# A change to a kernel

A Trainium2 kernel in raw Bass. Each change is traced through the code before it is run; then its result is given, and at the end why.

## The inputs

From the reference program:

~~~python
kernel_name = 'mk_macaron_d1_jaxref_r8_122c66'
~~~

The reference program's inputs, by name, type and shape:

~~~text
L0_attn_x: float32 [4, 512, 512]
L0_attn_Wq: float32 [512, 4096]
L0_attn_Wk: float32 [512, 1024]
L0_attn_Wv: float32 [512, 1024]
L0_attn_Wo: float32 [4096, 512]
L0_attn_bo: float32 [512]
L0_ffn_Wq: float32 [64, 512]
L0_ffn_Wr: float32 [48, 64]
L0_ffn_aux_keys: float32 [128, 64]
L0_ffn_aux_values: float32 [128, 512]
L0_ffn_Wvd: float32 [32, 512]
L0_ffn_Wvu: float32 [512, 32]
L0_ffn_Wu1: float32 [128, 512]
L0_ffn_bu1: float32 [128]
L0_ffn_Wu2: float32 [1, 128]
L0_ffn_bu2: float32 [1]
L0_ffn_gate_w1: float32 []
L0_ffn_gate_bias: float32 []
L0_ffn_log_rel: float32 [128]
~~~

## The kernel

This version passes the check below. Parts that the changes do not touch are left out, as marked.

~~~python
from contextlib import ExitStack
import concourse.bass as bass
from concourse import mybir
ALU = mybir.AluOpType
ACT = mybir.ActivationFunctionType
F32 = mybir.dt.float32
BF16 = mybir.dt.bfloat16
F16 = mybir.dt.float16
AX_X = mybir.AxisListType.X
P = 128
B, T, C = 4, 512, 512
NT = B * T // P
TB = T // P
CC = C // P
G, HG, D = 8, 4, 128
SCALE = float(D) ** -0.5
BOT, RDIM, NSLOT, VB = 64, 48, 128, 32
EPS = 1e-5
TAU_LOW, TAU_HIGH, EARLY_EXIT = 0.5, 2.0, 0.05
PSCALE = 1024.0
MASKED = 1e30
# ... lines 22 to 28 stand in the diff
def macaron_kernel(nc: bass.Bass, x, wqkv, wo, bo, cosq, sinq, cosk, sink,
                   f_wq, f_wr, f_wrT, f_keyT, f_valT, f_wvdT, f_wvuT, f_wu1T, f_bu1, f_wu2T,
                   f_bu2, f_gw, f_gb, f_lr, out):
    ctx = ExitStack()
    with ctx:
        def sb(name, shape, dt):
            return ctx.enter_context(nc.sbuf_tensor(name, shape, dt))
        def pb(name, shape, dt):
            return ctx.enter_context(nc.psum_tensor(name, shape, dt))
        def sem(name):
            return ctx.enter_context(nc.semaphore(name))
        X = sb("X", [P, NT, C], F32)
# ... lines 41 to 44 left out
        wraw = sb("wraw", [P, NPC, CC, D], F32)
        wh = sb("wh", [P, NPC, CC, D], BF16)
        wl = sb("wl", [P, NPC, CC, D], F16)
        woraw = sb("woraw", [P, HG, C], F32)
        woh = sb("woh", [P, HG, C], BF16)
        wol = sb("wol", [P, HG, C], F16)
        kTh, kTl = sb("kTh", [P, 2, T], BF16), sb("kTl", [P, 2, T], F16)
        vh, vl = sb("vh", [P, 2, TB, D], BF16), sb("vl", [P, 2, TB, D], F16)
# ... lines 53 to 61 stand in the diff
        bob = sb("bob", [P, C], F32)
# ... lines 63 to 69 stand in the diff
        fvalT, fwvdT = sb("fvalT", [P, CC, NSLOT], F32), sb("fwvdT", [P, CC, VB], F32)
        fwvuT = sb("fwvuT", [VB, C], F32)
        fwu1T = sb("fwu1T", [P, CC, P], F32)
        bu1, wu2T = sb("bu1", [P, 1], F32), sb("wu2T", [P, 1], F32)
        bu2, gw, gb = sb("bu2", [P, 1], F32), sb("gw", [P, 1], F32), sb("gb", [P, 1], F32)
# ... lines 75 to 79 left out
        v2h, v2l = sb("v2h", [P, C], BF16), sb("v2l", [P, C], F16)
        uh, ul = sb("uh", [P, CC, P], BF16), sb("ul", [P, CC, P], F16)
        gT = t2
        lv, lsum = sb("lv", [P, NT], F32), sb("lsum", [P, 1], F32)
        gt, gt2, gt3, gate = (sb(n, [P, NT], F32) for n in ("gt", "gt2", "gt3", "gate"))
        rsc = t1[:, 0, :].rearrange("p (t n) -> p t n", t=TB)
        mr = t1[:, 1:3, :].rearrange("p m (t n) -> p m t n", t=TB)
        asc = p[:, :, :].rearrange("p m n -> p (m n)")[:, 0:B * T].rearrange("p (t n) -> p t n", t=NT)
# ... lines 88 to 95 stand in the diff
        PV = pb("PV", [P, T], F32)
        SCf = SC[:, :, :].rearrange("p b n -> p (b n)")
# ... lines 98 to 105 stand in the diff
        fs_pe, fs_ev = sem("fs_pe"), sem("fs_ev")
        fs_hi, fs_lo = sem("fs_hi"), sem("fs_lo")
        ln_m = sem("ln_m")
        ln_v, ln_sd = sem("ln_v"), sem("ln_sd")
        ln_h, ln_t = sem("ln_h"), sem("ln_t")
        ln_hi, ln_lo = sem("ln_hi"), sem("ln_lo")
        bo_add = sem("bo_add")
        u_ps, u_g, u_l = sem("u_ps"), sem("u_g"), sem("u_l")
        g_lv, g_sum, g_ps = sem("g_lv"), sem("g_sum"), sem("g_ps")
        g_ex, g_exd = sem("g_ex"), sem("g_exd")
        r_sc, r_use = sem("r_sc"), sem("r_use")
        r_pen, r_am = sem("r_pen"), sem("r_am")
        r_mn, r_e = sem("r_mn"), sem("r_e")
        r_t, r_hi, r_lo = sem("r_t"), sem("r_hi"), sem("r_lo")
        r_aux, r_gs = sem("r_aux"), sem("r_gs")
        r_xd = sem("r_xd")
        r_xa, r_xp = sem("r_xa"), sem("r_xp")
        x_ab, x_up = sem("x_ab"), sem("x_up")
        w_hi, w_lo = sem("w_hi"), sem("w_lo")
        wo_hi, wo_lo = sem("wo_hi"), sem("wo_lo")
        s_q, s_k, s_v, s_o = sem("s_q"), sem("s_k"), sem("s_v"), sem("s_o")
# ... lines 127 to 136 stand in the diff
            return (TR if i < 2 else PJ)[:, i % 2, :]
        def score_bank(c, j):
# ... lines 139 to 154 stand in the diff
                a_, b_ = tasks_of(n_, h_)
                ALL += a_ + b_
        ALL += EPILOGUE
        BEFORE, last_of = {}, {}
        for t_ in ALL:
# ... lines 160 to 168 stand in the diff
            if kind == "V":
                return v_lo, n + 1
            return o_add, 4 * n + idx + 1
        def rep(g, first, last):
            return 0 if first else (G - 1 if last else 3)
# ... lines 174 to 180 left out
        def _(sp):
# ... lines 182 to 186 left out
                  (bu2[:, :], f_bu2.to_broadcast([P, 1])), (gw[:, :], f_gw.to_broadcast([P, 1])),
                  (gb[:, :], f_gb.to_broadcast([P, 1])), (lrb[:, :], f_lr.to_broadcast([P, NSLOT]))]
            assert len(fl) == NFL
            for dst, src in fl:
                sp.dma_start(dst, src).then_inc(ld_f, 16)
# ... lines 192 to 206 stand in the diff
                sp.dma_start(out_v[:, 4 * i:4 * i + 4, :], X[:, 4 * i:4 * i + 4, :]).then_inc(st_out, 16)
            sp.wait_ge(st_out, 64)
        @block.gpsimd
        def _(pool):
            nc.gpsimd.memset(ident[:, :], 0.0)
            nc.gpsimd.memset(maskw[:, :], 0.0)
# ... lines 213 to 218 left out
            def ffn(f):
                for c in range(4):
                    pool.wait_ge(r_pen, 4 * f + c + 1)
                    a4 = asc[:, 4 * c:4 * c + 4, :]
                    nc.gpsimd.tensor_tensor(a4, a4, mr[:, c % 2, :, :], ALU.add).then_inc(r_am, 1)
                for n in range(1, NT, 2):
                    pool.wait_ge(r_xa, 8 * f + n // 2 + 1)
                    nc.gpsimd.tensor_tensor(X[:, n, :], X[:, n, :], hbuf[:, n // 2 % 2, :],
                                            ALU.add).then_inc(r_xp, 1)
            ffn(0)
            pool.wait_ge(ld_t, 80)
            for n in range(NT):
                pool.wait_ge(ln_h, NT + n + 1)
                nc.gpsimd.tensor_tensor(X[:, n, :], X[:, n, :], bob[:, :], ALU.add).then_inc(bo_add, 1)
            def w_low(g, k):
                pool.wait_ge(w_hi, NPC * g + k + 1)
                nc.gpsimd.tensor_tensor(wl[:, k, :, :], wraw[:, k, :, :], wh[:, k, :, :],
                                        ALU.subtract).then_inc(w_lo, 1)
            def rope(kind, n, idx, n0, par):
                r = rope_index(kind, n, idx, n0)
                j = rope_index(kind, n0, idx, n0) % NROPE
                pool.wait_ge(rope_mul, r + 1)
                nc.gpsimd.tensor_tensor(t1[:, j, :], t1[:, j, :], t2[:, j, :], ALU.add).then_inc(rope_sum, 1)
                pool.wait_ge(rope_hi, r + 1)
                hi, lo = (qTh[:, idx, :], qTl[:, idx, :]) if kind == "Q" else (kTh[:, par, :], kTl[:, par, :])
                nc.gpsimd.tensor_tensor(lo, t1[:, j, :], hi, ALU.subtract).then_inc(rope_lo, 1)
            for k in range(NPC):
                w_low(0, k)
            for kind, n, idx, _ in PROLOGUE:
                if kind in "QK":
                    rope(kind, n, idx, n, n % 2)
            def body(g, first, last):
                g0 = rep(g, first, last)
# ... lines 252 to 258 stand in the diff
                                                        ALU.subtract).then_inc(wo_lo, 1)
                        qs, rest = tasks_of(n0, h)
                        for kind, m0, idx, _ in qs + rest:
                            if kind in "QK":
                                rope(kind, n + (m0 - n0), idx, m0, m0 % 2)
                        if not last:
                            for k in SPLIT_AT.get((b, h), []):
# ... lines 266 to 269 left out
        def _(act):
# ... lines 271 to 273 left out
            nc.scalar.copy(uh[:, :, :], fwu1T[:, :, :]).then_inc(fs_hi, 1)
            for c in range(CC):
                act.wait_ge(fs_pe, 5 + c)
                nc.scalar.copy(ah[:, c, :], PJ[:, c % 2, 0:2 * NSLOT]).then_inc(fs_hi, 1)
            act.wait_ge(fs_pe, 9)
            nc.scalar.copy(v2h[:, :], PV[:, :]).then_inc(fs_hi, 1)
# ... lines 280 to 289 left out
            def ffn(f):
                k = 2 * f
                def gelu(c):
# ... lines 293 to 295 left out
                    nc.scalar.activation(gT[:, c % 2, :], PJ[:, 0, :], ACT.Gelu_apprx_tanh,
                                         bias=bu1[:, 0:1]).then_inc(u_g, 1)
                roots(k)
                for c in range(4):
                    for n in range(4 * c, 4 * c + 4):
                        act.wait_ge(ln_t, NT * k + n + 1)
                        nc.scalar.copy(XTh[:, :, n * P:(n + 1) * P],
                                       TR[:, n % 2, :].rearrange("p (c t) -> p c t", c=CC)).then_inc(ln_hi, 1)
                        if n == 0:
                            act.wait_ge(x_ab, f + 1)
                        nc.scalar.activation(X[:, n, :], X[:, n, :], ACT.Identity, bias=xb[:, n:n + 1],
                                             scale=xa[:, n:n + 1]).then_inc(x_up, 1)
# ... lines 308 to 311 left out
                nc.scalar.activation(lv[:, :], gt[:, :], ACT.Ln, bias=1.0).then_inc(g_lv, 1)
                def exps(c):
                    act.wait_ge(r_mn, 4 * f + c + 1)
                    for n in range(4 * c, 4 * c + 4):
                        ins = nc.scalar.activation(asc[:, n, :], asc[:, n, :], ACT.Exp, bias=mnr[:, n:n + 1],
                                                   scale=-1.0, accum_out=sm[:, n:n + 1])
                    ins.then_inc(r_e, 1)
                exps(0)
                exps(1)
                for j in range(2):
                    act.wait_ge(g_ex, 2 * f + j + 1)
                    nc.scalar.activation(gt2[:, :], gt[:, :], ACT.Exp, scale=-1.0).then_inc(g_exd, 1)
                def turned(c):
                    act.wait_ge(r_t, 4 * f + c + 1)
                    nc.scalar.copy(eTh[:, c % 2, :], TR[:, c % 2, :]).then_inc(r_hi, 1)
                turned(0)
                for c in range(4):
# ... lines 329 to 332 left out
                    for n in (4 * c + 1, 4 * c + 3):
                        act.wait_ge(r_aux, NT * f + n + 1)
                        act.wait_ge(r_gs, 4 * f + c + 1)
                        if n >= 5:
                            act.wait_ge(r_xp, 8 * f + n // 2 - 1)
                        nc.scalar.activation(hbuf[:, n // 2 % 2, :], PJ[:, 0, :], ACT.Copy,
                                             scale=gs[:, n:n + 1]).then_inc(r_xa, 1)
# ... lines 340 to 349 stand in the diff
                act.wait_ge(rope_sum, r + 1)
                hi = qTh[:, idx, :] if kind == "Q" else kTh[:, par, :]
                nc.scalar.copy(hi, t1[:, j, :]).then_inc(rope_hi, 1)
# ... lines 353 to 366 stand in the diff
                if kind in "QK":
                    rope(kind, n, idx, n, n % 2)
                if kind == "V":
                    value_hi(n, n, bank)
            def body(g, first, last):
                g0 = rep(g, first, last)
                for b in range(B):
# ... lines 374 to 408 stand in the diff
                            for k in SPLIT_AT.get((b, h), []):
                                pc = PIECES[k]
# ... lines 411 to 420 stand in the diff
        def _(dve):
            chain = [0]
            def link(ins):
                chain[0] += 1
# ... lines 425 to 433 left out
            nc.vector.tensor_copy(rk[:, :], PV[0:RDIM, 0:NSLOT]).then_inc(fs_ev, 1)
            dve.wait_ge(fs_pe, 2)
            nc.vector.tensor_copy(rmat[:, :], TR[0:BOT, 0, 0:NSLOT]).then_inc(fs_ev, 1)
# ... lines 437 to 439 left out
            nc.vector.tensor_tensor(ul[:, :, :], fwu1T[:, :, :], uh[:, :, :], ALU.subtract).then_inc(fs_lo, 1)
            for c in range(CC):
                dve.wait_ge(fs_hi, c + 2)
                nc.vector.tensor_tensor(al[:, c, :], PJ[:, c % 2, 0:2 * NSLOT], ah[:, c, :],
                                        ALU.subtract).then_inc(fs_lo, 1)
            dve.wait_ge(fs_hi, 6)
            nc.vector.tensor_tensor(v2l[:, :], PV[:, :], v2h[:, :], ALU.subtract).then_inc(fs_lo, 1)
# ... lines 447 to 458 left out
            def layernorm(k):
                statistics(k)
                def normal(n, i):
                    xt = X[:, bass.ds(n, 1), :].rearrange("p a c -> p (a c)")
                    nc.vector.tensor_scalar(hbuf[:, i, :], xt, mv[:, bass.ds(n, 1), 0], rstd[:, bass.ds(n, 1)],
                                            ALU.subtract, ALU.mult).then_inc(ln_h, 1)
                def low(m, i):
                    dve.wait_ge(ln_hi, NT * k + 4 * m + i + 1)
                    cols = bass.ds(m * 4 * P + i * P, P)
                    nc.vector.tensor_tensor(XTl[:, :, cols], turn_bank(i).rearrange("p (c t) -> p c t", c=CC),
                                            XTh[:, :, cols], ALU.subtract).then_inc(ln_lo, 1)
# ... lines 470 to 478 left out
            def ffn(f):
# ... lines 480 to 482 left out
                nc.vector.scalar_tensor_tensor(out=xb[:, :], in0=mv[:, :, 0], scalar=-0.5, in1=rstd[:, :],
                                               op0=ALU.mult, op1=ALU.mult).then_inc(x_ab, 1)
                def normal(n):
                    nc.vector.tensor_scalar(hbuf[:, n % 2, :], X[:, n, :], mv[:, n, 0:1], rstd[:, n:n + 1],
                                            ALU.subtract, ALU.mult).then_inc(ln_h, 1)
                def route(c, step):
                    a4 = asc[:, 4 * c:4 * c + 4, :]
                    if step < 2:
                        bank = score_bank(c, step).rearrange("p (t n) -> p t n", t=2)
# ... lines 492 to 496 left out
                        nc.vector.scalar_tensor_tensor(out=a4[:, ts, :], in0=bank[:, :, NSLOT:2 * NSLOT],
                                                       scalar=-BOT ** -0.5, in1=lr2, op0=ALU.mult,
                                                       op1=ALU.subtract).then_inc(r_use, 1)
# ... lines 500 to 504 left out
                    if step == 3:
# ... lines 506 to 510 left out
                        nc.vector.tensor_scalar(mr[:, c % 2, :, :], mr[:, c % 2, :, :], 0.99 * SELECTED, MASKED,
                                                ALU.is_gt, ALU.mult).then_inc(r_pen, 1)
                def minima(c):
                    dve.wait_ge(r_am, 4 * f + c + 1)
                    nc.vector.tensor_reduce(mnr[:, 4 * c:4 * c + 4], asc[:, 4 * c:4 * c + 4, :], AX_X,
                                            ALU.min).then_inc(r_mn, 1)
                normal(0)
                for c in range(6):
                    for i in range(4):
# ... lines 520 to 524 left out
                        if n < NT:
                            dve.wait_ge(ln_hi, NT * k + n + 1)
                            nc.vector.tensor_tensor(XTl[:, :, n * P:(n + 1) * P],
                                                    TR[:, n % 2, :].rearrange("p (c t) -> p c t", c=CC),
                                                    XTh[:, :, n * P:(n + 1) * P], ALU.subtract).then_inc(ln_lo, 1)
                    if c == 0:
                        link(nc.vector.reciprocal(gt2[:, :], ve[:, :]))
                        nc.vector.tensor_tensor(gt[:, :], mv[:, :, 1], gt2[:, :], ALU.mult).then_inc(g_lv, 1)
# ... lines 533 to 559 left out
                def low(c):
# ... lines 561 to 563 left out
                    nc.vector.tensor_tensor(gs[:, c4], sm[:, c4], gate[:, c4], ALU.mult).then_inc(r_gs, 1)
                    dve.wait_ge(r_hi, 4 * f + c + 1)
                    nc.vector.tensor_tensor(eTl[:, c % 2, :], TR[:, c % 2, :], eTh[:, c % 2, :],
                                            ALU.subtract).then_inc(r_lo, 1)
# ... lines 568 to 574 left out
                for c in range(4):
# ... lines 576 to 579 left out
                    for n in (4 * c, 4 * c + 2):
                        dve.wait_ge(r_aux, NT * f + n + 1)
                        nc.vector.scalar_tensor_tensor(out=X[:, n, :], in0=SC[:, 2, :], scalar=gs[:, n:n + 1],
                                                       in1=X[:, n, :], op0=ALU.mult, op1=ALU.add).then_inc(r_xd, 1)
# ... lines 584 to 593 left out
            def rope(kind, n, idx, n0, bank):
                r = rope_index(kind, n, idx, n0)
                r0 = rope_index(kind, n0, idx, n0)
                j, (c_, s_) = r0 % NROPE, ((cq, sq) if kind == "Q" else (ck, sk))
                if kind == "Q":
                    dve.wait_ge(s_q, 4 * n + idx + 1)
                else:
                    dve.wait_ge(s_k, n + 1)
# ... lines 602 to 623 stand in the diff
                                               in1=oTh[:, b % 2, h, :], op0=ALU.mult,
                                               op1=ALU.subtract).then_inc(o_lo, 1)
            for kind, n, idx, bank in PROLOGUE:
                if kind in "QK":
# ... lines 628 to 670 stand in the diff
                                rope(kind, m, idx, m0, bank)
                            if kind == "V":
                                value_lo(m, m0, bank)
                            if kind == "O":
                                project_add(m, idx, m0 % B, bank)
                                if m0 >= (G - 1) * B:
                                    dve.wait_ge(o_add, 4 * m + idx + 1)
# ... lines 678 to 685 stand in the diff
                dve.wait_ge(o_add, 4 * n + idx + 1)
                moments(TB * (n % B) + idx)
            dve.wait_ge(o_add, 4 * G * B)
            ffn(1)
        @block.tensor
        def _(pe):
            mm = nc.tensor.matmul
            def mm3(out_, lh, ll, rh, rl, start, stop):
                mm(out_, lh, rh, start=start, stop=False)
                mm(out_, lh, rl, start=False, stop=False)
                return mm(out_, ll, rh, start=False, stop=stop)
            pe.wait_ge(ld_f, 16 * NFL)
            mm(PV[0:RDIM, 0:NSLOT], fwrT[:, :], fkeyT[:, :], start=True, stop=True).then_inc(fs_pe, 1)
            pe.wait_ge(fs_ev, 1)
            mm(TR[0:BOT, 0, 0:NSLOT], fwr[:, :], rk[:, :], start=True, stop=True).then_inc(fs_pe, 1)
# ... lines 701 to 711 left out
            mm(PV[:, :], u1T[:, :], fwvuT[:, :], start=True, stop=True).then_inc(fs_pe, 1)
            pe.wait_ge(cst, 1)
            def layernorm(k):
                with pe.Fori(0, NT // 4) as m:
                    for i in range(4):
                        pe.wait_ge(ln_h, NT * k + 4 * m + i + 1)
                        pe.wait_ge(ln_lo, NT * k + 4 * m + i - 3)
# ... lines 719 to 722 left out
            def ffn(f):
                k = 2 * f
                if f:
                    pe.wait_ge(o_add, 4 * G * B)
# ... lines 727 to 740 left out
                def score(c, i):
# ... lines 742 to 744 left out
                    bank = score_bank(c, i // 2)[:, (i % 2) * 2 * NSLOT:(i % 2 + 1) * 2 * NSLOT]
# ... lines 746 to 751 left out
                for c in range(5):
                    for i in range(4):
                        n = 4 * c + i
                        if c < 4:
                            pe.wait_ge(ln_h, NT * k + n + 1)
                            if n >= 2:
                                pe.wait_ge(ln_lo, NT * k + n - 1)
# ... lines 759 to 762 left out
                        if c and i == 0:
                            if c == 1:
                                pe.wait_ge(fs_lo, 6)
                            pe.wait_ge(ln_lo, NT * k + 4 * c)
# ... lines 767 to 773 left out
                mm(PV[:, NT:NT + 1], ones[:, :], lsum[:, :], start=True, stop=True).then_inc(g_ps, 1)
                def turn(c):
                    pe.wait_ge(r_e, 4 * f + c + 1)
                    for i in range(TB):
                        ins = nc.tensor.transpose(TR[:, c % 2, i * P:(i + 1) * P], asc[:, 4 * c + i, :], ident[:, :])
                    ins.then_inc(r_t, 1)
# ... lines 780 to 793 left out
            def proj(kind, n, idx, n0, bank):
# ... lines 795 to 797 left out
                if before:
                    bk, bn, bi, _ = before
                    pe.wait_ge(*consumed(bk, n + (bn - n0), bi, bn))
                if kind in "QKV":
                    k = PIECES.index(kind + (str(idx) if kind == "Q" else ""))
                    return b, k
                return b, None
# ... lines 805 to 811 stand in the diff
                        ins = mm3(out_, wh[:, k, c, :], wl[:, k, c, :], XTh[:, c, xs], XTl[:, c, xs],
                                  c == 0, c == CC - 1)
                    ins.then_inc(s_q if kind == "Q" else s_k, 1)
                elif kind == "V":
                    pe.wait_ge(w_lo, NPC * g + k + 1)
                    for t in range(TB):
                        ts = slice(b * T + t * P, b * T + (t + 1) * P)
                        for c in range(CC):
                            ins = mm3(out_[:, t * D:(t + 1) * D], XTh[:, c, ts], XTl[:, c, ts],
                                      wh[:, k, c, :], wl[:, k, c, :], c == 0, c == CC - 1)
                    ins.then_inc(s_v, 1)
                else:
                    if idx == 0:
                        pe.wait_ge(o_lo, 4 * n + 4)
                        pe.wait_ge(wo_lo, HG * g + HG)
                    ts = slice(idx * P, (idx + 1) * P)
                    for h in range(HG):
# ... lines 829 to 856 stand in the diff
                    if s0 > 0:
                        pe.wait_ge(d_min, 3 * s + k - 2)
                    for i in tiles:
                        w = (i + 1) * P
                        ts = slice(i * P, w)
                        o = SCf[:, SOFF[i]:SOFF[i] + w]
# ... lines 863 to 865 left out
                        ins = mm(o, ql, kh, start=False, stop=True)
                    ins.then_inc(s_sc, 1)
            pe.wait_ge(ln_lo, 2 * NT)
            for kind, n, idx, bank in PROLOGUE:
# ... lines 870 to 919 stand in the diff
    from concourse.bass_utils import run_bass_kernel_spmd
    a = {k: np.asarray(v) for k, v in inputs.items()}
    perm = np.concatenate([np.arange(0, D, 2), np.arange(1, D, 2)])
    wq = a["L0_attn_Wq"].reshape(CC, P, G, HG, D)[..., perm].transpose(2, 1, 3, 0, 4)
    wk = a["L0_attn_Wk"].reshape(CC, P, G, D)[..., perm].transpose(2, 1, 0, 3)
    wv = a["L0_attn_Wv"].reshape(CC, P, G, D).transpose(2, 1, 0, 3)
    parts = {"K": wk, "V": wv, **{f"Q{h}": wq[:, :, h] for h in range(HG)}}
    wqkv = np.stack([parts[k] for k in PIECES], axis=2)
    wo = a["L0_attn_Wo"].reshape(G, HG, D, C).transpose(0, 2, 1, 3)
# ... lines 929 to 951 left out
~~~

## The check

Each version is built for the chip and then run in the instruction-level simulator with its race detector on. The run must end, and the outputs must be finite and agree with the reference within bounds. A version can fail by a data race, a semaphore race, a deadlock, NaN or inf, wrong values, a read of memory that it has not written, or a refusal by the build. The simulator fills memory that was never written with NaN and refuses most reads of bytes that still belong to an earlier tile.

## Change 1, to the kernel above

~~~diff
--- before.py
+++ after.py
@@ -22,7 +22,8 @@
 SELECTED = -3e38
 SOFF = [896, 1024, 512, 0]
 SBANKS = [[3], [2, 0], [1]]
-TOFF = [0, 512, 896, 1152]
+ORDER = [3, 2, 0, 1]
+POFF = [0, 256, 768, 1536]
 NP_ = 1280
 PIECES = ["K", "Q0", "Q1", "V", "Q2", "Q3"]
 NPC = len(PIECES)
@@ -53,9 +54,12 @@
         qTh, qTl = sb("qTh", [P, HG, T], BF16), sb("qTl", [P, HG, T], F16)
         t1, t2 = sb("t1", [P, NROPE, T], F32), sb("t2", [P, NROPE, T], F32)
         p = sb("p", [P, 2, NP_], F32)
-        pTh, pTl = sb("pTh", [P, NP_], F16), sb("pTl", [P, NP_], F16)
+        phl = sb("phl", [P, 2, 2 * NP_], F16)
+        pTf = sb("pTf", [P, 2 * 2 * TB * TB * P // 2], F32)
+        pT = pTf[:, :].bitcast(F16).rearrange("p (m k i t) -> p m k i t", m=2, k=2 * TB, i=TB)
         oTh, oTl = sb("oTh", [P, 2, HG, T], BF16), sb("oTl", [P, 2, HG, T], F16)
         mn, rs, ri = sb("mn", [P, 2, TB], F32), sb("rs", [P, 2, TB], F32), sb("ri", [P, 2, TB], F32)
+        ri0 = sb("ri0", [P, TB], F32)
         ident = sb("ident", [P, P], F32)
         maskw = sb("maskw", [P, T], F32)
         ones = sb("ones", [P, P], F32)
@@ -63,7 +67,7 @@
         st = sb("st", [P, NT, 6], F32)
         mv = sb("mv", [P, NT, 2], F32)
         ve, sd, rstd, nw = (sb(n, [P, NT], F32) for n in ("ve", "sd", "rstd", "nw"))
-        hbuf = sb("hbuf", [P, 4, C], F32)
+        hbuf = pTf[:, 0:4 * C].rearrange("p (m c) -> p m c", m=4)
         fwq = sb("fwq", [BOT, C], F32)
         fwr, fwrT = sb("fwr", [RDIM, BOT], F32), sb("fwrT", [BOT, RDIM], F32)
         fkeyT = sb("fkeyT", [BOT, NSLOT], F32)
@@ -88,8 +92,9 @@
         m8 = sb("m8", [P, TB, 8], F32)
         mnr, sm, gs = sb("mnr", [P, NT], F32), sb("sm", [P, NT], F32), sb("gs", [P, NT], F32)
         xa, xb = sb("xa", [P, NT], F32), sb("xb", [P, NT], F32)
-        eTh = pTh[:, 0:2 * T].rearrange("p (m t) -> p m t", m=2)
-        eTl = pTl[:, 0:2 * T].rearrange("p (m t) -> p m t", m=2)
+        eTh, eTl = phl[:, 0, 0:2 * T], phl[:, 1, 0:2 * T]
+        eTh = eTh.rearrange("p (m t) -> p m t", m=2)
+        eTl = eTl.rearrange("p (m t) -> p m t", m=2)
         PJ = pb("PJ", [P, 2, T], F32)
         SC = pb("SC", [P, 3, T], F32)
         TR = pb("TR", [P, 2, T], F32)
@@ -98,8 +103,8 @@
         ld_x = [sem(f"ld_x{i}") for i in range(4)]
         ld_f = sem("ld_f")
         ld_t = sem("ld_t")
-        ld_w = sem("ld_w")
-        ld_wo = sem("ld_wo")
+        ld_w = [sem(f"ld_w{k}") for k in range(NPC)]
+        ld_wo = [sem(f"ld_wo{k}") for k in range(HG)]
         st_out = sem("st_out")
         cst0, cst = sem("cst0"), sem("cst")
         dch = sem("dch")
@@ -127,10 +132,10 @@
         rope_mul, rope_sum = sem("rope_mul"), sem("rope_sum")
         rope_hi, rope_lo = sem("rope_hi"), sem("rope_lo")
         v_hi, v_lo = sem("v_hi"), sem("v_lo")
-        s_sc, d_min, a_exp = sem("s_sc"), sem("d_min"), sem("a_exp")
-        d_norm = sem("d_norm")
-        d_sc = sem("d_sc")
-        s_tr, tr_hi, tr_lo = sem("s_tr"), sem("tr_hi"), sem("tr_lo")
+        s_sc, d_sc, d_min, a_exp = sem("s_sc"), sem("d_sc"), sem("d_min"), sem("a_exp")
+        d_rec, d_norm = sem("d_rec"), sem("d_norm")
+        a_ph, d_pl, sp_pl = sem("a_ph"), sem("d_pl"), sem("sp_pl")
+        p_turned = [[sem(f"p_turned{m}{i}") for i in range(TB)] for m in range(2)]
         s_pv, o_hi, o_lo = sem("s_pv"), sem("o_hi"), sem("o_lo")
         o_add = sem("o_add")
         def turn_bank(i):
@@ -139,16 +144,23 @@
             return SC[:, j, :] if c % 2 == 0 else (PJ[:, 1, :], SC[:, 2, :])[j]
         x_v = x.rearrange("(n p) c -> p n c", p=P)
         out_v = out.rearrange("(n p) c -> p n c", p=P)
+        def proj_bank(i):
+            return (PJ if i < 2 else TR)[:, i % 2, :]
         def tasks_of(n, h):
-            q = [("Q", n, h + 2, 0)] if h < 2 else [("Q", n + 1, h - 2, 3 - h)]
-            rest = {0: [("K", n + 1, 0, 1)],
-                    1: [("O", n - 1, 0, 1), ("O", n - 1, 1, 0)],
-                    2: [("V", n + 1, 0, 0), ("O", n - 1, 2, 1)],
-                    3: [("O", n - 1, 3, 1)]}[h]
+            r = 10 * (n % 2)
+            q = [("Q", n, h + 2, r) if h == 0 else ("Q", n, h + 2, r + 2) if h == 1 else
+                 ("Q", n + 1, h - 2, r + 5) if h == 2 else ("Q", n + 1, h - 2, r + 7)]
+            rest = {0: [("O", n - 2, 3, r + 1)],
+                    1: [("K", n + 1, 0, r + 3), ("O", n - 1, 0, r + 4)],
+                    2: [("O", n - 1, 1, r + 6)],
+                    3: [("V", n + 1, 0, r + 8), ("O", n - 1, 2, r + 9)]}[h]
             ok = lambda t: 0 <= t[1] < G * B
-            return [t for t in q if ok(t)], [t for t in rest if ok(t)]
-        PROLOGUE = [("K", 0, 0, 0), ("V", 0, 0, 1), ("Q", 0, 0, 1), ("Q", 0, 1, 0)]
-        EPILOGUE = [("O", G * B - 1, i, (i + 1) % 2) for i in range(TB)]
+            bank = lambda t: (t[0], t[1], t[2], t[3] % 4)
+            return [bank(t) for t in q if ok(t)], [bank(t) for t in rest if ok(t)]
+        PROLOGUE = [("K", 0, 0, 0), ("V", 0, 0, 1), ("Q", 0, 0, 2), ("Q", 0, 1, 3)]
+        LASTN = G * B - 1
+        EPILOGUE = [("O", LASTN - 1, 3, 0), ("O", LASTN, 0, 1), ("O", LASTN, 1, 2), ("O", LASTN, 2, 3),
+                    ("O", LASTN, 3, 0)]
         ALL = list(PROLOGUE)
         for n_ in range(G * B):
             for h_ in range(HG):
@@ -160,9 +172,7 @@
             BEFORE[t_[:3]] = last_of.get(t_[3])
             last_of[t_[3]] = t_
         def rope_index(kind, n, idx, n0):
-            if kind == "K":
-                return 0 if n0 == 0 else 5 * n - 1
-            return 5 * n + (1, 2, 3, 5 if n0 < G * B - 1 else 4)[idx]
+            return 5 * n if kind == "K" else 5 * n + idx + 1
         def consumed(kind, n, idx, n0):
             if kind in "QK":
                 return rope_mul, rope_index(kind, n, idx, n0) + 1
@@ -192,15 +202,24 @@
             for dst, src in ((bob[:, :], bo.to_broadcast([P, C])), (cq[:, :], cosq), (sq[:, :], sinq),
                              (ck[:, :], cosk), (sk[:, :], sink)):
                 sp.dma_start(dst, src).then_inc(ld_t, 16)
-            sp.dma_start(wraw[:, :, :, :], wqkv[0]).then_inc(ld_w, 16)
-            sp.dma_start(woraw[:, :, :], wo[0]).then_inc(ld_wo, 16)
+            for k in range(NPC):
+                sp.dma_start(wraw[:, k, :, :], wqkv[0, :, k, :, :]).then_inc(ld_w[k], 16)
+            for k in range(HG):
+                sp.dma_start(woraw[:, k, :], wo[0, :, k, :]).then_inc(ld_wo[k], 16)
+            def turn(s, par):
+                for k, i in enumerate(ORDER):
+                    w = (i + 1) * P
+                    sp.wait_ge(d_pl, 4 * s + k + 1)
+                    sp.sem_inc(sp_pl)
+                    sp.dma_start_transpose(pT[:, par, 0:2 * (i + 1), i, :],
+                                           phl[:, par, POFF[i]:POFF[i] + 2 * w]).then_inc(p_turned[par][i], 16)
             def body(g, first, last):
-                if not last:
-                    sp.wait_ge(w_lo, NPC * g + NPC)
-                    sp.dma_start(wraw[:, :, :, :], wqkv[g + 1]).then_inc(ld_w, 16)
-                    sp.wait_ge(wo_lo, HG * g + HG)
-                    sp.dma_start(woraw[:, :, :], wo[g + 1]).then_inc(ld_wo, 16)
+                for b in range(B):
+                    for h in range(HG):
+                        if not (first and b == 0 and h == 0):
+                            turn(4 * (B * g + b) + h - 1, (h + 1) % 2)
             bodies(sp, body)
+            turn(G * B * HG - 1, 1)
             for i in range(4):
                 sp.wait_ge(r_xd, NT // 2 + 2 * i + 2)
                 sp.wait_ge(r_xp, NT // 2 + 2 * i + 2)
@@ -252,7 +271,7 @@
                 for b in range(B):
                     for h in range(HG):
                         n, n0 = B * g + b, B * g0 + b
-                        if b == 1 and h == 0:
+                        if b == 1 and h == 1:
                             for k in range(HG):
                                 pool.wait_ge(wo_hi, HG * g + k + 1)
                                 nc.gpsimd.tensor_tensor(wol[:, k, :], woraw[:, k, :], woh[:, k, :],
@@ -340,10 +359,16 @@
             ffn(0)
             layernorm(1)
             def w_high(g, k, wait):
-                act.wait_ge(ld_w, 16 * g + 16)
+                act.wait_ge(ld_w[k], 16 * g + 16)
                 if wait:
                     act.wait_ge(*wait)
                 nc.scalar.copy(wh[:, k, :, :], wraw[:, k, :, :]).then_inc(w_hi, 1)
+            def w_load(g, k):
+                act.wait_ge(w_lo, NPC * g + k + 1)
+                act.dma_start(wraw[:, k, :, :], wqkv[g + 1, :, k, :, :]).then_inc(ld_w[k], 16)
+            def wo_load(g, k):
+                act.wait_ge(wo_lo, HG * g + k + 1)
+                act.dma_start(woraw[:, k, :], wo[g + 1, :, k, :]).then_inc(ld_wo[k], 16)
             def rope(kind, n, idx, n0, par):
                 r = rope_index(kind, n, idx, n0)
                 j = rope_index(kind, n0, idx, n0) % NROPE
@@ -353,14 +378,24 @@
             def value_hi(n, n0, bank):
                 act.wait_ge(s_v, n + 1)
                 nc.scalar.copy(vh[:, n0 % 2, :, :],
-                               PJ[:, bank, :].rearrange("p (a d) -> p a d", a=TB)).then_inc(v_hi, 1)
-            def p_hi(s, j):
-                act.wait_ge(s_tr, 4 * s + j + 1)
-                w = (TB - j) * P
-                nc.scalar.copy(pTh[:, TOFF[j]:TOFF[j] + w], TR[:, j % 2, 0:w]).then_inc(tr_hi, 1)
+                               proj_bank(bank).rearrange("p (a d) -> p a d", a=TB)).then_inc(v_hi, 1)
             def out_hi(s, b, h):
                 act.wait_ge(s_pv, s + 1)
                 nc.scalar.mul(oTh[:, b % 2, h, :], PV[:, :], 1.0 / PSCALE).then_inc(o_hi, 1)
+            def exps(s, par):
+                for k, tiles in enumerate(SBANKS):
+                    act.wait_ge(d_min, 3 * s + k + 1)
+                    for i in tiles:
+                        pt = p[:, par, SOFF[i]:SOFF[i] + (i + 1) * P]
+                        ins = nc.scalar.activation(pt, pt, ACT.Exp, bias=mn[:, par, i:i + 1], scale=-1.0,
+                                                   accum_out=rs[:, par, i:i + 1])
+                    ins.then_inc(a_exp, 1)
+            def p_hi(s, par):
+                act.wait_ge(d_norm, s + 1)
+                for i in ORDER:
+                    w = (i + 1) * P
+                    nc.scalar.activation(phl[:, par, POFF[i]:POFF[i] + w], p[:, par, SOFF[i]:SOFF[i] + w], ACT.Copy,
+                                         scale=ri[:, par, i:i + 1]).then_inc(a_ph, 1)
             for k in range(NPC):
                 w_high(0, k, None)
             for kind, n, idx, bank in PROLOGUE:
@@ -374,35 +409,21 @@
                     for h in range(HG):
                         n, n0 = B * g + b, B * g0 + b
                         s = 4 * n + h
-                        prev = not (first and b == 0 and h == 0)
-                        pb_, ph_ = ((b - 1) % B if h == 0 else b), (h - 1) % HG
-                        if prev:
-                            p_hi(s - 1, 0)
-                            p_hi(s - 1, 1)
-                        for k, tiles in enumerate(SBANKS):
-                            act.wait_ge(d_min, 3 * s + k + 1)
-                            for i in tiles:
-                                w = (i + 1) * P
-                                ins = nc.scalar.activation(
-                                    p[:, h % 2, SOFF[i]:SOFF[i] + w], p[:, h % 2, SOFF[i]:SOFF[i] + w], ACT.Exp,
-                                    bias=mn[:, h % 2, i:i + 1], scale=-1.0, accum_out=rs[:, h % 2, i:i + 1])
-                            ins.then_inc(a_exp, 1)
-                        if prev:
-                            p_hi(s - 1, 2)
-                            p_hi(s - 1, 3)
-                            qs, rest = tasks_of(n0 if h else n0 - 1, ph_)
-                            for kind, m0, idx, _ in qs + rest:
-                                if kind in "QK":
-                                    rope(kind, n + (m0 - n0), idx, m0, m0 % 2)
-                        if b == 1 and h == 0:
-                            act.wait_ge(ld_wo, 16 * g + 16)
+                        par = h % 2
+                        if b == 1 and h == 1:
                             if not first:
                                 act.wait_ge(s_o, 16 * g)
                             for k in range(HG):
+                                act.wait_ge(ld_wo[k], 16 * g + 16)
                                 nc.scalar.copy(woh[:, k, :], woraw[:, k, :]).then_inc(wo_hi, 1)
-                        if prev:
-                            out_hi(s - 1, pb_, ph_)
-                        for kind, m0, idx, bank in tasks_of(n0, h)[1]:
+                        exps(s, par)
+                        if not (first and b == 0 and h < 2):
+                            out_hi(s - 2, b if h >= 2 else b - 1, (h - 2) % HG)
+                        p_hi(s, par)
+                        qs, rest = tasks_of(n0, h)
+                        for kind, m0, idx, bank in qs + rest:
+                            if kind in "QK":
+                                rope(kind, n + (m0 - n0), idx, m0, m0 % 2)
                             if kind == "V":
                                 value_hi(n + (m0 - n0), m0, bank)
                         if not last:
@@ -411,10 +432,13 @@
                                 reader = {"K": (s_k, 4 * g + 4), "V": (s_v, 4 * g + 4)}.get(
                                     pc, (s_q, 16 * g + 12 + int(pc[1:] or 0) + 1 if pc[0] == "Q" else 0))
                                 w_high(g + 1, k, reader)
+                            for k in LOAD_AT.get((b, h), []):
+                                w_load(g, k)
+                            for k in LOAD_WO_AT.get((b, h), []):
+                                wo_load(g, k)
             bodies(act, body)
             SL = G * B * HG
-            for j in range(TB):
-                p_hi(SL - 1, j)
+            out_hi(SL - 2, B - 1, HG - 2)
             out_hi(SL - 1, B - 1, HG - 1)
             ffn(1)
         @block.vector
@@ -602,22 +626,39 @@
                 if r0 >= NROPE:
                     dve.wait_ge(rope_lo, r - NROPE + 1)
                 H = P // 2
-                nc.vector.tensor_tensor(t1[:, j, :], PJ[:, bank, :], c_[:, :], ALU.mult)
-                nc.vector.tensor_tensor(t2[0:H, j, :], PJ[H:P, bank, :], s_[0:H, :], ALU.mult)
-                nc.vector.tensor_tensor(t2[H:P, j, :], PJ[0:H, bank, :], s_[H:P, :], ALU.mult).then_inc(rope_mul, 1)
+                q = proj_bank(bank)
+                nc.vector.tensor_tensor(t1[:, j, :], q, c_[:, :], ALU.mult)
+                nc.vector.tensor_tensor(t2[0:H, j, :], q[H:P, :], s_[0:H, :], ALU.mult)
+                nc.vector.tensor_tensor(t2[H:P, j, :], q[0:H, :], s_[H:P, :], ALU.mult).then_inc(rope_mul, 1)
             def value_lo(n, n0, bank):
                 dve.wait_ge(v_hi, n + 1)
-                nc.vector.tensor_tensor(vl[:, n0 % 2, :, :], PJ[:, bank, :].rearrange("p (a d) -> p a d", a=TB),
+                nc.vector.tensor_tensor(vl[:, n0 % 2, :, :], proj_bank(bank).rearrange("p (a d) -> p a d", a=TB),
                                         vh[:, n0 % 2, :, :], ALU.subtract).then_inc(v_lo, 1)
             def project_add(n, i, b, bank):
                 dve.wait_ge(s_o, 4 * n + i + 1)
                 xt = X[:, TB * b + i, :]
-                nc.vector.tensor_tensor(xt, PJ[:, bank, :], xt, ALU.add).then_inc(o_add, 1)
-            def p_lo(s, j):
-                dve.wait_ge(tr_hi, 4 * s + j + 1)
-                w = (TB - j) * P
-                nc.vector.tensor_tensor(pTl[:, TOFF[j]:TOFF[j] + w], TR[:, j % 2, 0:w], pTh[:, TOFF[j]:TOFF[j] + w],
-                                        ALU.subtract).then_inc(tr_lo, 1)
+                nc.vector.tensor_tensor(xt, proj_bank(bank), xt, ALU.add).then_inc(o_add, 1)
+            def minima(s, s0, par):
+                if s0 >= 2:
+                    dve.wait_ge(d_pl, 4 * s - 4)
+                for k, tiles in enumerate(SBANKS):
+                    dve.wait_ge(s_sc, 3 * s + k + 1)
+                    dve.sem_inc(d_sc)
+                    for i in tiles:
+                        w = (i + 1) * P
+                        ins = nc.vector.tensor_tensor_reduce(
+                            out=p[:, par, SOFF[i]:SOFF[i] + w], in0=SCf[:, SOFF[i]:SOFF[i] + w],
+                            in1=maskw[:, T - w:T], scale=1.0, scalar=3e38, op0=ALU.add, op1=ALU.min,
+                            accum_out=mn[:, par, i:i + 1])
+                    ins.then_inc(d_min, 1)
+            def p_lo(s, par, k):
+                i = ORDER[k]
+                w = (i + 1) * P
+                dve.wait_ge(a_ph, 4 * s + k + 1)
+                hi = phl[:, par, POFF[i]:POFF[i] + w]
+                nc.vector.scalar_tensor_tensor(out=phl[:, par, POFF[i] + w:POFF[i] + 2 * w],
+                                               in0=p[:, par, SOFF[i]:SOFF[i] + w], scalar=ri[:, par, i:i + 1],
+                                               in1=hi, op0=ALU.mult, op1=ALU.subtract).then_inc(d_pl, 1)
             def out_lo(s, b, h):
                 dve.wait_ge(o_hi, s + 1)
                 nc.vector.scalar_tensor_tensor(out=oTl[:, b % 2, h, :], in0=PV[:, :], scalar=1.0 / PSCALE,
@@ -628,43 +669,30 @@
                     rope(kind, n, idx, n, bank)
                 if kind == "V":
                     value_lo(n, n, bank)
-            d_rec = sem("d_rec")
             def body(g, first, last):
                 g0 = rep(g, first, last)
                 for b in range(B):
                     for h in range(HG):
                         n, n0 = B * g + b, B * g0 + b
-                        s = 4 * n + h
+                        s, par = 4 * n + h, h % 2
                         prev = not (first and b == 0 and h == 0)
-                        pb_, ph_ = ((b - 1) % B if h == 0 else b), (h - 1) % HG
+                        minima(s, 4 * n0 + h, par)
                         if prev:
-                            p_lo(s - 1, 0)
-                            p_lo(s - 1, 1)
-                        for k, tiles in enumerate(SBANKS):
-                            dve.wait_ge(s_sc, 3 * s + k + 1)
-                            dve.sem_inc(d_sc)
-                            for i in tiles:
-                                w = (i + 1) * P
-                                ins = nc.vector.tensor_tensor_reduce(
-                                    out=p[:, h % 2, SOFF[i]:SOFF[i] + w], in0=SCf[:, SOFF[i]:SOFF[i] + w],
-                                    in1=maskw[:, T - w:T], scale=1.0, scalar=3e38, op0=ALU.add, op1=ALU.min,
-                                    accum_out=mn[:, h % 2, i:i + 1])
-                            ins.then_inc(d_min, 1)
+                            p_lo(s - 1, 1 - par, 0)
+                            p_lo(s - 1, 1 - par, 1)
+                        dve.wait_ge(a_exp, 3 * s + 3)
+                        nc.vector.reciprocal(ri0[:, :], rs[:, par, :]).then_inc(d_rec, 1)
                         if prev:
-                            p_lo(s - 1, 2)
-                            p_lo(s - 1, 3)
-                        dve.wait_ge(a_exp, 3 * s + 3)
-                        nc.vector.reciprocal(ri[:, h % 2, :], rs[:, h % 2, :]).then_inc(d_rec, 1)
+                            p_lo(s - 1, 1 - par, 2)
                         dve.wait_ge(d_rec, s + 1)
-                        for i in range(TB - 1, -1, -1):
-                            pt = p[:, h % 2, SOFF[i]:SOFF[i] + (i + 1) * P]
-                            ins = nc.vector.tensor_scalar(pt, pt, ri[:, h % 2, i:i + 1], PSCALE, ALU.mult, ALU.mult)
-                        ins.then_inc(d_norm, 1)
+                        nc.vector.tensor_scalar_mul(ri[:, par, :], ri0[:, :], PSCALE).then_inc(d_norm, 1)
+                        if prev:
+                            p_lo(s - 1, 1 - par, 3)
                         qs, rest = tasks_of(n0, h)
                         for kind, m0, idx, bank in qs:
                             rope(kind, n + (m0 - n0), idx, m0, bank)
-                        if prev:
-                            out_lo(s - 1, pb_, ph_)
+                        if not (first and b == 0 and h < 2):
+                            out_lo(s - 2, b if h >= 2 else b - 1, (h - 2) % HG)
                         for kind, m0, idx, bank in rest:
                             m = n + (m0 - n0)
                             if kind == "K":
@@ -678,8 +706,9 @@
                                     moments(TB * (m0 % B) + idx)
             bodies(dve, body)
             SL = G * B * HG
-            for j in range(TB):
-                p_lo(SL - 1, j)
+            for k in range(TB):
+                p_lo(SL - 1, 1, k)
+            out_lo(SL - 2, B - 1, HG - 2)
             out_lo(SL - 1, B - 1, HG - 1)
             for kind, n, idx, bank in EPILOGUE:
                 project_add(n, idx, n % B, bank)
@@ -805,7 +834,7 @@
             def project(kind, n, idx, n0, bank, g):
                 b, k = proj(kind, n, idx, n0, bank)
                 xs = slice(b * T, (b + 1) * T)
-                out_ = PJ[:, bank, :]
+                out_ = proj_bank(bank)
                 if kind in "QK":
                     pe.wait_ge(w_lo, NPC * g + k + 1)
                     for c in range(CC):
@@ -829,28 +858,24 @@
                         ins = mm3(out_, oTh[:, b % 2, h, ts], oTl[:, b % 2, h, ts], woh[:, h, :], wol[:, h, :],
                                   h == 0, h == HG - 1)
                     ins.then_inc(s_o, 1)
-            def transposed(s, s0, j):
-                if j == 0:
-                    pe.wait_ge(d_norm, s + 1)
-                if s0 > 0 or j >= 2:
-                    pe.wait_ge(tr_lo, 4 * s + j - 1)
-                else:
-                    pe.wait_ge(ln_lo, 2 * NT)
-                for i in range(j, TB):
-                    ins = nc.tensor.transpose(TR[:, j % 2, (i - j) * P:(i - j + 1) * P],
-                                              p[:, s0 % 2, SOFF[i] + j * P:SOFF[i] + (j + 1) * P], ident[:, :])
-                ins.then_inc(s_tr, 1)
-            def attend(s, s0, j):
-                pe.wait_ge(tr_lo, 4 * s + j + 1)
-                if j == 0:
-                    if s0 > 0:
-                        pe.wait_ge(o_lo, s)
-                par = (s0 // 4) % 2
-                w = (TB - j) * P
-                ins = mm3(PV[:, j * P:T], vh[:, par, j, :], vl[:, par, j, :], pTh[:, TOFF[j]:TOFF[j] + w],
-                          pTl[:, TOFF[j]:TOFF[j] + w], j == 0, j == TB - 1)
-                if j == TB - 1:
-                    ins.then_inc(s_pv, 1)
+            def attend(s, n, n0, h):
+                par = h % 2
+                for i in ORDER:
+                    pe.wait_ge(p_turned[par][i], 16 * (2 * n + h // 2) + 16)
+                if h == 0:
+                    pe.wait_ge(v_lo, n + 1)
+                if n0 > 0 or h > 0:
+                    pe.wait_ge(o_lo, s)
+                flat = pT[:, par, :, :, :].rearrange("p k i t -> p (k i t)")
+                for j in range(TB):
+                    at = (2 * j + 1) * TB * P + j * P
+                    hi = pT[:, par, j, j:TB, :]
+                    if j < TB - 1:
+                        lo = flat[:, at:at + (TB - j) * (TB + 1) * P].rearrange("p (i q) -> p i q", i=TB - j)[:, :, 0:P]
+                    else:
+                        lo = flat[:, at:at + P]
+                    ins = mm3(PV[:, j * P:T], vh[:, n0 % 2, j, :], vl[:, n0 % 2, j, :], hi, lo, j == 0, j == TB - 1)
+                ins.then_inc(s_pv, 1)
             def scores(s, s0, n, n0, h):
                 pe.wait_ge(rope_lo, rope_index("Q", n, h, n0) + 1)
                 for k, tiles in enumerate(SBANKS):
@@ -870,50 +895,36 @@
                 if kind == "V":
                     pass
                 project(kind, n, idx, n, bank, 0)
-            pe.wait_ge(v_lo, 1)
             def body(g, first, last):
                 g0 = rep(g, first, last)
                 for b in range(B):
                     for h in range(HG):
                         n, n0 = B * g + b, B * g0 + b
                         s, s0 = 4 * n + h, 4 * n0 + h
-                        prev = s0 > 0
                         def run(tasks):
                             for kind, m0, idx, bank in tasks:
                                 project(kind, n + (m0 - n0), idx, m0, bank, g + (m0 // B - g0))
-                        if prev:
-                            transposed(s - 1, s0 - 1, 0)
-                            transposed(s - 1, s0 - 1, 1)
                         scores(s, s0, n, n0, h)
-                        if prev:
-                            if h == 1:
-                                pe.wait_ge(v_lo, n + 1)
-                            attend(s - 1, s0 - 1, 0)
-                            transposed(s - 1, s0 - 1, 2)
-                            attend(s - 1, s0 - 1, 1)
-                            transposed(s - 1, s0 - 1, 3)
                         qs, rest = tasks_of(n0, h)
                         run(qs)
-                        if prev:
-                            attend(s - 1, s0 - 1, 2)
-                            attend(s - 1, s0 - 1, 3)
+                        if s0 >= 2:
+                            n_, n0_ = (n, n0) if h >= 2 else (n - 1, n0 - 1)
+                            attend(s - 2, n_, n0_, (h - 2) % HG)
                         run(rest)
             bodies(pe, body)
             SL = G * B * HG
-            transposed(SL - 1, SL - 1, 0)
-            transposed(SL - 1, SL - 1, 1)
-            attend(SL - 1, SL - 1, 0)
-            transposed(SL - 1, SL - 1, 2)
-            attend(SL - 1, SL - 1, 1)
-            transposed(SL - 1, SL - 1, 3)
-            attend(SL - 1, SL - 1, 2)
-            attend(SL - 1, SL - 1, 3)
-            for kind, n, idx, bank in EPILOGUE:
+            attend(SL - 2, LASTN, LASTN, HG - 2)
+            kind, n, idx, bank = EPILOGUE[0]
+            project(kind, n, idx, n, bank, G - 1)
+            attend(SL - 1, LASTN, LASTN, HG - 1)
+            for kind, n, idx, bank in EPILOGUE[1:]:
                 project(kind, n, idx, n, bank, G - 1)
             ffn(1)
 NROPE = 4
 NFL = 14
-SPLIT_AT = {(2, 1): [0], (2, 3): [1], (3, 0): [2, 3], (3, 1): [4], (3, 2): [5]}
+SPLIT_AT = {(2, 2): [0], (2, 3): [1], (3, 0): [2], (3, 1): [3], (3, 2): [4], (3, 3): [5]}
+LOAD_AT = {(0, 1): [0], (0, 2): [1], (0, 3): [2], (1, 0): [3], (1, 2): [4], (1, 3): [5]}
+LOAD_WO_AT = {(3, 0): [0], (3, 1): [1], (3, 2): [2], (3, 3): [3]}
 def kernel(**inputs):
     import numpy as np
     import concourse.bacc as bacc
~~~

### Trace

1. Hunks in order.
   - Constants: `ORDER` and `POFF` replace `TOFF`.
   - Buffers: `phl` (hi then lo per tile) and `pTf`/`pT` replace `pTh`/`pTl`. `ri0` is new. `hbuf` becomes a view of `pTf`, and `eTh`/`eTl` become views of `phl`.
   - Semaphores: `ld_w` and `ld_wo` are split per piece. `a_ph`, `d_pl`, `sp_pl` and eight `p_turned` are new. `s_tr`, `tr_hi` and `tr_lo` go.
   - Tasks: four projection banks (PJ, TR), a new task order, and a simpler `rope_index`.
   - SP: issues DMA transposes. ACT: issues weight loads and makes `phl` hi.
   - DVE: `minima`, and `p_lo` into `phl`. PE: `attend(s-2)` from `pT`, with no PE transposes of p. New `SPLIT_AT`, `LOAD_AT` and `LOAD_WO_AT`.

2. Layout of `phl`. Tile i takes 2(i+1)·128 columns: tile 0 0..256, tile 1 256..768, tile 2 768..1536, tile 3 1536..2560. The row is 2·1280 = 2560, so the tiles are disjoint and end exactly at the edge.

3. Layout of `pT`. `pTf` holds 4096 fp32 = 8192 fp16, or 4096 per parity = 8·4·128. The transpose puts hi key block j of tile i at (k=j, i) and lo at (k=i+1+j, i). In `attend`, lo starts at (2j+1)·512+128j with stride 640, which is k+1 and i+1 together, so it matches. Slice ends are 3072 (j=0), 3584 (j=1), 2816+1280 = 4096 (j=2) and 3968+128 = 4096 (j=3). Every block read was written.

4. Could `p_hi(s)` overwrite `phl[par]` while the DMA of s-2 still reads it? ACT runs `out_hi(s-2)` first, which waits `s_pv >= s-1`. PE raises that in `attend(s-2)` after all four `p_turned[par][i]` waits. The same chain protects `pT[par]` from the DMA of s, whose `d_pl` follows `a_ph(s)`.

5. `p_turned` counts. Slot 4n+h has 2n+h//2 predecessors of its parity, so the wait is 16·(2n+h//2)+16: s=0 gives 16, s=2 gives 32, and the last slot (n=31, h=3) gives 1024. The Trainium skill's DMA page warns that two DMAs in flight on one semaphore make a wait ambiguous. Here slot s+2 starts only after PE consumed slot s, and tiles have separate semaphores. One wait has one meaning.

6. Two transposing streams at once would corrupt each other, as that page also says. All transposes are issued from `sp`, and ACT issues plain loads only. The operands are 2-byte, the source has 128 partitions, the destination is SBUF, and offsets are multiples of 256 bytes.

7. `p`, `mn`, `rs`, `ri`. `minima(s)` waits `d_pl >= 4s-4`, that is all `p_lo(s-2)`, each behind its `a_ph`. ACT and DVE reads of `p[par]` and `ri[par]` are then complete. For `ri0`, `reciprocal(s)` needs `a_exp >= 3s+3`. ACT reaches those exps only after `p_hi(s-1)` waited `d_norm >= s`, so the earlier read of `ri0` has ended. The `d_rec` wait covers read after write.

8. Rope order. Prologue r = 0,1,2. At n: Q2 5n+3, Q3 5n+4, K(n+1) 5n+5, Q0 5n+6, Q1 5n+7. This is consecutive, DVE, ACT and Pool follow it, and 20 per group keeps `% NROPE` stable across groups.

9. Projection banks. Ten tasks per n use positions r..r+9, with r alternating 0 and 10, so the cycle is unbroken. `BEFORE` supplies the consumer wait. At n, h=1, Q at r+2 follows V(n) of the previous n and waits `v_lo`. O tiles run (n-2,3), (n-1,0), (n-1,1), (n-1,2), so `s_o` and `o_add` rise in order. The epilogue begins with (30,3), and DVE and PE agree. TR's last layernorm readers are covered by `pe.wait_ge(ln_lo, 2 * NT)`.

10. Do `oTh`, `vh`, `kTh` survive? `out_hi(4n)` waits for `attend(4n)` at iteration 4n+2, after O(n-2,3) at 4n on PE, where matmuls complete in order. V(n+1) is projected at 4n+3, after `attend(4n-1)` at 4n+1. K(n+1) at 4n+1 follows all scores of n-1. The parity of `b-1` at b=0 is 1, as for b=3.

11. Weights. K of group g is last read at (2,1) and split at (2,2). Q0: (2,2) then (2,3). Q1: (2,3) then (3,0). V: (2,3) then (3,1). Q2: (3,0) then (3,2). Q3: (3,1) then (3,3). New users come at (3,1), (3,2), (3,3), (3,3), (0,0) and (0,1), all later than their splits. Loads wait `w_lo`, and each `ld_w[k]` has one load in flight. `woh` is rewritten at (1,1) after `s_o >= 16g`. Its last O, (4g-1,3), runs at (1,0), so no circular wait forms.

12. Deadlock on iteration s. PE scores(s) → DVE minima → ACT exps → DVE reciprocal and `d_norm`. PE attend(s-2) needs `d_pl` of s-2, finished in DVE iteration s-1. ACT `out_hi(s-2)` then needs only that attend. DVE `out_lo(s-2)` follows the Q rope. ACT reaches its rope wait after `p_hi(s)`, whose `d_norm` DVE has raised before its own rope. No cycle. The tail has SP `turn(127,1)`, DVE p_lo(127), PE attend(126), O(30,3), attend(127), in a consistent order.

13. Aliases. `hbuf` is exactly parity 0 of `pT`. The first DMA there follows s=0 scores, behind the layernorm transposes on PE. In ffn(1), DVE writes `hbuf` after waiting all `o_add`. `eTh`/`eTl` writes likewise follow all transposes.

14. Space. Growth is 10240+16384+16-8192-5120 = 13328 bytes. Printed allocations, with `XTh`/`XTl` at 32 KiB and the trig tables at 8 KiB inferred from their uses, sum to about 221256 bytes. `ah`/`al`, `lrb`, `rk`, `rmat` and `u1T` add perhaps 6 KiB, giving near 227400 against 229376 active. The skill's usable figure after 16 KiB of descriptor scratch is 208 KiB = 212992, which this exceeds. The same estimate for the kernel before gives about 214000, also above 212992, yet it builds. The scratch setting and several allocations are in lines left out, and no GpSimd DMA is printed, so the limit is not decided on the page.

15. Semaphores total roughly 91 of the 256 on the core, of which some are reserved. `ACT.Copy` with a per-partition scale and the SBUF `scalar_tensor_tensor` are legal on their engines.

16. Weighing. No race, miscount or cycle appears. The riskiest new access is the transpose DMA into `pT[par]` against PE's older read, closed by `act.wait_ge(s_pv, s + 1)` in `out_hi` ahead of `p_hi`. The remaining doubt is a build refusal over SBUF space. The forecast is a pass.

Verdict before the run: it passes the check (chance of passing: 70 in 100).

### Result

The version passed the check. It also gave the right result on a Trainium2 chip.

## Why change 1 passed

A near version failed with a data race:

~~~text
RaceCondition: Single-core race (core 0)
WRITE(p) without proper synchronization with prior op READ(p) which is DVE instruction #282, but this WRITE is only synchronized with DVE instructions through #281.
Prior Instruction I-3456 : DVE TensorScalarPtr wait:S[a_ph]>=3 out=[dt.float16@phl_set+128:[[5120, 128], [1, 128]]] in=[dt.float32@p_set+896:[[2560, 128], [1, 128]], dt.float32@ri_set:[[8, 128], [1, 1]], dt.float16@phl_set:[[5120, 128], [1, 128]]] op0=AluOpType.mult reverse0=False op1=AluOpType.subtract reverse1=False apply_transpose=False is_tensor_scalar_addr=False is_scalar_tensor_tensor=True is_tensor_tensor_scan=False negate_second_output=False  update:S[d_pl]++1
[cut]
~~~

From that version to this one:

~~~diff
--- before.py
+++ after.py
@@ -639,5 +639,7 @@
                 xt = X[:, TB * b + i, :]
                 nc.vector.tensor_tensor(xt, proj_bank(bank), xt, ALU.add).then_inc(o_add, 1)
-            def minima(s, par):
+            def minima(s, s0, par):
+                if s0 >= 2:
+                    dve.wait_ge(d_pl, 4 * s - 4)
                 for k, tiles in enumerate(SBANKS):
                     dve.wait_ge(s_sc, 3 * s + k + 1)
@@ -675,5 +677,5 @@
                         s, par = 4 * n + h, h % 2
                         prev = not (first and b == 0 and h == 0)
-                        minima(s, par)
+                        minima(s, 4 * n0 + h, par)
                         if prev:
                             p_lo(s - 1, 1 - par, 0)
~~~

The easiest place to break is the reuse of `p[:, par]` two slots later. `p_lo(s - 2)` reads it on DVE, and `minima(s)` overwrites it, also on DVE. `dve.wait_ge(d_pl, 4 * s - 4)` holds the write until all four `p_lo(s - 2)` have raised `d_pl`; at s=2 the value is 4.

The near version lacks that wait. Its message names a READ(p) with `wait:S[a_ph]>=3` at `p_set+896`. That is `p_lo(0, 0, 2)`: `4 * s + k + 1` is 3, `ORDER[2]` is 0 and `SOFF[0]` is 896. The writer is cut; likely it is `minima(2)` on tile 0. Order reaches only #281, likely the `reciprocal` just before that read, which `dve.wait_ge(d_rec, s + 1)` covers. That would explain why the reads for k=0 and k=1, issued earlier, are not the ones reported, and k=2 is.

The rule comes from the message and the repair together, since the writer's line is cut: the checker wants a wait even between two DVE instructions. In the older code DVE waited for `a_exp` and `d_rec` in each slot, and the last readers of `p` were the PE transposes, which stood ahead of the next scores in PE's queue. Having the low part on DVE read `p` instead of `TR` created this need.

The trace in hindsight. Step 7 decided it: it quotes the `d_pl >= 4s-4` wait and takes it as covering all `p_lo(s-2)`, which the near run confirms. Steps 4 and 5 close the transpose DMA reuse through `s_pv` and `p_turned`; 16·63+16 is 1024. Step 3's ends 3072, 3584, 4096 and 4096 recount, as do the rope and weight orders of steps 8 and 11. Step 14's growth of 13328 bytes and its sum of 221256 recount too, but the further 6 KiB and the inferred `XTh`/`XTl` and trig sizes rest on left-out lines. The build settles that doubt: the version fits. Step 15's 91 semaphores recount from the printed declarations.

To carry over. When a buffer's last reader moves onto the engine that later overwrites it, look for a wait that covers that last read, or an explicit drain, before the overwrite, since this checker does not accept queue order alone between two DVE instructions and a wait on an earlier instruction covers only what precedes it.
